# A change to a kernel

A Trainium2 kernel in raw Bass. Each change is traced through the code before it is run; then its result is given, and at the end why.

## The inputs

From the reference program:

~~~python
kernel_name = 'mk_gnn_preln_d2_gnn_r8_5f0a21'
~~~

The reference program's inputs, by name, type and shape:

~~~text
x: float32 [1250, 512]
src: int32 [20000]
dst: int32 [20000]
edge_type_2: int32 [20000]
node_vec1: float32 [1250, 1]
L0_gnn_f_w1: float32 [64, 16]
L0_gnn_f_b1: float32 [16]
L0_gnn_f_w2: float32 [16, 16]
L0_gnn_f_b2: float32 [16]
L0_gnn_s1_w: float32 [4, 16, 512]
L0_gnn_s1_b: float32 [4, 512]
L0_gnn_b1_w: float32 [4, 16, 512]
L0_gnn_b1_b: float32 [4, 512]
L0_gnn_wq: float32 [4, 512, 512]
L0_gnn_bq: float32 [4, 512]
L0_gnn_wk: float32 [4, 512, 512]
L0_gnn_bk: float32 [4, 512]
L0_gnn_wv: float32 [4, 512, 512]
L0_gnn_bv: float32 [4, 512]
L0_gnn_wo: float32 [4, 512, 512]
L0_gnn_bo: float32 [4, 512]
L0_gnn_s2_w: float32 [4, 16, 512]
L0_gnn_s2_b: float32 [4, 512]
L0_gnn_b2_w: float32 [4, 16, 512]
L0_gnn_b2_b: float32 [4, 512]
L0_gnn_m_w1: float32 [4, 512, 512]
L0_gnn_m_b1: float32 [4, 512]
L0_gnn_m_w2: float32 [4, 512, 512]
L0_gnn_m_b2: float32 [4, 512]
L1_gnn_basis1: float32 [30, 512, 512]
L1_gnn_att1: float32 [2, 30]
L1_gnn_gate_w1: float32 [2, 512, 1]
L1_gnn_root1: float32 [512, 512]
L1_gnn_bias1: float32 [512]
L1_gnn_basis2: float32 [30, 512, 512]
L1_gnn_att2: float32 [2, 30]
L1_gnn_gate_w2: float32 [2, 512, 1]
L1_gnn_root2: float32 [512, 512]
L1_gnn_bias2: float32 [512]
~~~

## The kernel

This version passes the check below. Parts that the changes do not touch are left out, as marked.

~~~python
import math
import concourse.bass as bass
from concourse import mybir
from contextlib import ExitStack
def gnn_kernel(nc, x_in, src, dst, edge_type, noise,
               f_w1, f_b1, f_w2, f_b2, s1_w, s1_b, b1_w, b1_b, wq, bq, wk, bk, wv, bv, wo, bo,
               s2_w, s2_b, b2_w, b2_b, m_w1, m_b1, m_w2, m_b2,
               basis1, att1, gate_w1, root1, bias1, basis2, att2, gate_w2, root2, bias2, out,
               edge_table, x_lat, score_bias, adj, rel_w, h_rgcn):
    fp32, f32r, bf16, f16 = mybir.dt.float32, mybir.dt.float32r, mybir.dt.bfloat16, mybir.dt.float16
    i32, i16 = mybir.dt.int32, mybir.dt.int16
    ALU, ACT, AX = mybir.AluOpType, mybir.ActivationFunctionType, mybir.AxisListType
    N, D = x_in.shape
    E = src.shape[0]
    T = 125
    NT = N // T
    W = 2 * T
    NP = N // W
    LAYERS = wq.shape[0]
    C = f_w2.shape[0]
    F2 = f_w1.shape[0]
    H = D // 128
# ... lines 23 to 36 left out
    Q = D // 4
    ctx = ExitStack()
    with ctx:
# ... lines 40 to 42 left out
        ones_r = sb("ones_r", [128, 128], f32r)
# ... lines 44 to 52 left out
        b1_col = sb("b1_col", [128, H])
# ... lines 54 to 64 left out
        END = nc.sbuf_usable_end
        class Map:
            def __init__(self, at):
                self.at = at
            def __call__(self, name, shape, dt=fp32):
                size = 2 if dt in (bf16, f16, i16) else 4
                for n in shape[1:]:
                    size *= n
                t = nc.alloc_sbuf_tensor_at(name, shape, dt, offset=self.at)
                self.at += (size + 31) // 32 * 32
                assert self.at <= END, (name, self.at, END)
                return t
        m = Map(BASE)
# ... lines 78 to 81 left out
        q_raw = m("q_raw", [128, H, N])
# ... lines 83 to 101 stand in the diff
        pT_hi = [m(f"pT_hi{i}", [T, NT, W], f32r) for i in range(2)]
# ... lines 103 to 108 stand in the diff
        w2_hi, w2_lo = m("w2_hi", [128, 4, D], f32r), m("w2_lo", [128, 4, D], f32r)
        bo3, b23 = m("bo3", [128, D], f32r), m("b23", [128, D], f32r)
# ... lines 111 to 128 stand in the diff
        self_term = m("self_term", [T, NT, D])
        wr_hi = [m(f"wr_hi{i}", [128, 4, D], f32r) for i in range(3)]
        wr_lo = [m(f"wr_lo{i}", [128, 4, D], f32r) for i in range(3)]
        RG = m.at
# ... lines 133 to 167 left out
        ph = m("ph", [F2, N])
# ... lines 169 to 196 left out
        PS = ctx.enter_context(nc.psum_tensor("PS", [128, 8, 512], fp32))
        class Signal:
            def __init__(self, name, setup=0, layer=0, unit=1):
                self.sem = ctx.enter_context(nc.semaphore(name))
                self.setup, self.layer, self.unit = setup, layer, unit
# ... lines 202 to 205 left out
        def wait(eng, s, where, i):
            eng.wait_ge(s.sem, value(s, where, i))
# ... lines 208 to 212 left out
        def phase_begins(eng, where, i):
            for s in ENDS:
                wait(eng, s, where, i)
        x_loaded = [Signal(f"x_loaded{i}", (3, 2)[i], (6, 4)[i], 16) for i in range(2)]
# ... lines 217 to 234 stand in the diff
        k_ps = Signal("k_ps", 0, 20)
# ... lines 236 to 259 left out
        wo_ps = Signal("wo_ps", 0, 10)
# ... lines 261 to 268 stand in the diff
        def plain(name):
            return ctx.enter_context(nc.semaphore(name))
        (consts, edges_in, noise_in, fw_in, att_in, sp_passed, bias_cols_ps, table_filled, table_in, h0_ready) = map(plain, (
             "consts", "edges_in", "noise_in", "fw_in", "att_in", "sp_passed", "bias_cols_ps", "table_filled", "table_in", "h0_ready"))
# ... lines 273 to 302 left out
        MLP_GROUPS = [(x_added, 0), (x_added, 1)]
# ... lines 304 to 308 left out
        def bank_of(groups, s, i):
            return 4 + groups.index((s, i)) % 4
# ... lines 311 to 314 left out
        RC = 2 * EC
# ... lines 316 to 319 left out
        def pair_rows(a, p):
# ... lines 321 to 326 stand in the diff
                sp.dma_start(t[0:full, :], a[0:full * EC].rearrange("(p c) -> p c", c=EC)).then_inc(edges_in, 16)
                sp.dma_start(t[full:full + 1, 0:E - full * EC],
                             a[full * EC:E].rearrange("(p c) -> p c", p=1)).then_inc(edges_in, 16)
            sp.dma_start(ph[:], noise.rearrange("n a -> (a n)").partition_broadcast(F2)).then_inc(noise_in, 16)
# ... lines 331 to 350 left out
            for n in range(NL):
# ... lines 352 to 354 left out
                rows = (basis1, basis2)[l].rearrange("b (i q) d -> i b q d", q=Q)
# ... lines 356 to 361 stand in the diff
            for t in range(NT):
                sp.wait_ge(count_t_done, t + 1)
# ... lines 364 to 383 stand in the diff
                for p in range(2):
                    wait(sp, x_stored[p], lay, -1)
# ... lines 386 to 395 stand in the diff
                phase_begins(sp, lay, 0)
                for p in range(NP):
                    for a in range(2):
                        if p >= 2:
# ... lines 400 to 420 stand in the diff
            for l, (root, bias) in enumerate(((root1, bias1), (root2, bias2))):
# ... lines 422 to 426 left out
                sp.dma_start(rb_raw[:], bias.rearrange("(a n) -> a n", a=1)).then_inc(r_small_in, 16)
# ... lines 428 to 529 left out
        def _(pe):
# ... lines 531 to 592 left out
            def mods(lay, ph, p, a, mod):
                i = NP * 2 * ph + 2 * p + a
# ... lines 595 to 601 stand in the diff
                g.then_inc(mod_ps.sem, 1)
            def transposed(lay, ph, p, a, y):
                i = NP * 2 * ph + 2 * p + a
# ... lines 605 to 610 left out
            def columns(bank, c, w_hi, w_lo, x_hi, x_lo, x_lo_ready):
                o = PS[:, bank, 0:W]
                f = slice(128 * c, 128 * (c + 1))
                for k in range(4):
                    pe.matmul(o, w_hi[:, k, f], x_hi[:, k, :], start=(k == 0), stop=False)
                    pe.matmul(o, w_lo[:, k, f], x_hi[:, k, :], start=False, stop=False)
                x_lo_ready()
# ... lines 618 to 631 stand in the diff
                for a in range(2):
                    mods(lay, 0, 0, a, mod3)
                for a in range(2):
                    transposed(lay, 0, 0, a, yt[0])
                for p in range(NP):
                    s = p % 2
                    if p + 1 < NP:
                        mods(lay, 0, p + 1, 0, mod3)
                    wait(pe, yT_hi_done, lay, 2 * p + 1)
# ... lines 641 to 647 stand in the diff
                                lo_ready).then_inc(k_ps.sem, 1)
# ... lines 649 to 655 stand in the diff
                                lo_ready).then_inc(q_ps.sem, 1)
# ... lines 657 to 663 stand in the diff
                        rows(bank_of(QKV_GROUPS, v_lo_done, 2 * p + a), a, yT_hi[s], yT_lo[s], wv_hi, wv_lo,
# ... lines 665 to 713 left out
                def out_proj(p):
                    wait(pe, oT_lo_done, lay, p)
# ... lines 716 to 727 stand in the diff
                    if p + 1 < NP:
# ... lines 729 to 750 stand in the diff
# ... lines 751 to 753 left out
            for l in range(2):
# ... lines 755 to 813 left out
# ... lines 814 to 819 stand in the diff
                act.wait_ge(rank_ps, c + 1)
                act.activation(tot[:].rearrange("p k c -> p (k c)")[:, c * RC:(c + 1) * RC],
                               PS[:, 2 + c % 2, 0:RC], ACT.Copy).then_inc(tot_out, 1)
            act.wait_ge(phase_ready, 1)
            act.activation(ph[:], ph[:], ACT.Sin, scale=2.0 * math.pi).then_inc(sin_done, 1)
            act.wait_ge(z1_ps, 1)
            for j, (c0, cn) in enumerate(CH):
                z = act.activation(z2[:, c0:c0 + cn], PS[0:C, 4 + j, 0:cn], ACT.Exp, bias=fb[:, 2:3], scale=-1.0)
            z.then_inc(z1_exp, 1)
            for n in range(NW):
                l, q0 = divmod(16 * n, Q)
                if n == 8:
                    for p in range(NP):
                        act.wait_ge(h0_ready, p + 1)
                        act.dma_start(pair_rows(x_lat, p), x0[p][:]).then_inc(x_stored[p % 2].sem, 16)
# ... lines 835 to 837 left out
                act.activation(w_out[n % 2][:], PS[:, n % 2, :], ACT.Copy).then_inc(basis_out, 1)
# ... lines 839 to 844 left out
            def group_to_int(it, b, first):
# ... lines 846 to 848 left out
                act.activation(count_add[b][:].rearrange("p (j s) -> p j s", j=3), PS[0:T, 3 * b:3 * b + 3, 0:SB], ACT.Copy)\
# ... lines 850 to 852 left out
            with act.Fori(1, NG // 2) as it:
                for b in range(2):
# ... lines 855 to 860 stand in the diff
                if t >= 2:
                    act.wait_ge(adj_stored[t % 2], 16 * (t // 2))
# ... lines 863 to 868 stand in the diff
                if before:
                    before()
                act.activation(dst_t[:, :, T * a:T * (a + 1)],
# ... lines 872 to 886 stand in the diff
                    for c in range(4):
                        wait(act, k_ps, lay, 4 * p + c)
                        act.activation(k_hi[:, c, cols], PS[:, bank_of(QKV_GROUPS, k_lo_done, 4 * p + c), 0:W],
                                       ACT.Identity, bias=bk_col[:, c:c + 1]).then_inc(k_hi_done.sem, 1)
                    for c in range(4):
                        wait(act, q_ps, lay, 4 * p + c)
                        act.activation(q_raw[:, c, cols], PS[:, bank_of(QKV_GROUPS, q_done, 4 * p + c), 0:W],
                                       ACT.Identity, bias=bq_col[:, c:c + 1]).then_inc(q_done.sem, 1)
                    for a in range(2):
# ... lines 896 to 900 left out
                        act.activation(v_hi[:, 2 * p + a, :], PS[0:T, bank_of(QKV_GROUPS, v_lo_done, 2 * p + a), :],
                                       ACT.Copy).then_inc(v_hi_done.sem, 1)
# ... lines 903 to 952 left out
                def o_high(p):
                    if p >= 2:
                        wait(act, wo_ps, lay, 2 * (p - 2) + 1)
# ... lines 956 to 978 stand in the diff
# ... lines 979 to 982 left out
            for l in range(2):
# ... lines 984 to 986 left out
                for n in range(3):
                    act.wait_ge(r_w_in, 16 * (3 * l + n + 1))
                    act.activation(wr_hi[n][:], w_rawr[:], ACT.Copy).then_inc(r_w_hi, 1)
# ... lines 990 to 1021 left out
        def _(v):
            links = {"setup": 0, "layer": 0, "final": 0}
            def link(ins, where):
                kind = where if isinstance(where, str) else "layer"
                ins.then_inc(chain.sem, 1)
                wait(v, chain, where, links[kind])
                links[kind] += 1
            def norm_stats(where, i, x):
                s = i % 2
                for a in range(2):
                    last = v.bn_stats(bn[0:T, a, :], x[:, a, :])
                link(last, where)
                v.memset(wait_slot[0:1, 0:1], 0.0)
                for a in range(2):
                    last = v.bn_aggr(mv[0:T, s, 2 * a:2 * a + 2], bn[0:T, a, :])
                link(last, where)
                v.tensor_scalar(var_eps[0:T, s, :], mv[0:T, s, 1:4:2], EPS, None, ALU.add).then_inc(var_ready.sem, 1)
            def norm_apply(where, i, x, y):
                s = i % 2
                wait(v, rstd_ready, where, i)
                for a in range(2):
                    last = v.tensor_scalar(y[:, a, :], x[:, a, :], mv[0:T, s, 2 * a:2 * a + 1], rstd[0:T, s, a:a + 1],
                                           ALU.subtract, ALU.mult)
                last.then_inc(x_used.sem, 1)
# ... lines 1046 to 1051 stand in the diff
            v.tensor_copy(payload[:, :, 0], src_i[:])
            link(v.tensor_copy(typ_f[:], typ_i[:]), "setup")
            link(v.tensor_scalar(tile_f[:], dst_f[:], 1.0 / T, 0.5 / T - 0.5, ALU.mult, ALU.add), "setup")
            link(v.tensor_scalar(tile_f[:], tile_f[:], MAGIC, None, ALU.add), "setup")
            link(v.tensor_scalar(tile_f[:], tile_f[:], MAGIC, None, ALU.subtract), "setup")
            v.scalar_tensor_tensor(payload[:, :, 1], tile_f[:], -float(T), dst_f[:], ALU.mult, ALU.add)
            link(v.tensor_scalar(typ_f[:], typ_f[:], 0.0, float(NT), ALU.not_equal, ALU.mult), "setup")
            link(v.tensor_tensor(bucket[:], typ_f[:], tile_f[:], ALU.add), "setup")
# ... lines 1060 to 1064 left out
            link(v.tensor_copy(freq_off[:, 0:1], freq_i[:].bitcast(i32)), "setup")
            link(v.tensor_scalar(freq_off[:, 1:2], freq_off[:, 0:1], F2 / 2 - 0.5, 0.25, ALU.is_gt, ALU.mult), "setup")
            link(v.scalar_tensor_tensor(freq_off[:, 0:1], freq_off[:, 1:2], -2.0 * F2, freq_off[:, 0:1],
                                        ALU.mult, ALU.add), "setup")
            link(v.tensor_scalar(freq_off[:, 0:1], freq_off[:, 0:1], 1.0, 1.0 / 16, ALU.add, ALU.mult), "setup")
            link(v.tensor_scalar(ph[:], ph[:], freq_off[:, 0:1], freq_off[:, 1:2], ALU.mult, ALU.add), "setup")
            link(v.tensor_scalar(ph_int[:], ph[:], MAGIC, None, ALU.add), "setup")
            link(v.tensor_scalar(ph_int[:], ph_int[:], MAGIC, None, ALU.subtract), "setup")
            link(v.tensor_tensor(ph[:], ph[:], ph_int[:], ALU.subtract), "setup")
            v.tensor_scalar(fb[:, 2:3], fb[:, 0:1], -1.0, None, ALU.mult)
            v.tensor_scalar(ph[:], ph[:], 0.4999999, -0.4999999, ALU.min, ALU.max).then_inc(phase_ready, 1)
            for c in range(NRC):
                v.wait_ge(rank_ps, c + 1)
                last = v.tensor_copy(rank[:].rearrange("p k c -> p (k c)")[:, c * RC:(c + 1) * RC], PS[:, c % 2, 0:RC])
# ... lines 1079 to 1086 left out
                link(v.tensor_copy(b_t[:, :, 0:step], a_t[:, :, 0:step]), "setup")
# ... lines 1088 to 1090 left out
            link(v.tensor_tensor(other[:], incl[:], tot[:], ALU.subtract), "setup")
            link(v.tensor_scalar(grp[:], incl[:, :, EC - 1], GE - 1.0, 1.0 / GE, ALU.add, ALU.mult), "setup")
            link(v.tensor_scalar(grp[:], grp[:], 0.5 / GE - 0.5, MAGIC, ALU.add, ALU.add), "setup")
            link(v.tensor_scalar(grp[:], grp[:], MAGIC, None, ALU.subtract), "setup")
            link(v.tensor_reduce(large[:], grp[0:1, :], AX.X, ALU.max), "setup")
# ... lines 1096 to 1100 left out
                link(v.tensor_copy(b_t[:, 0:step], g_t[:, 0:step]), "setup")
# ... lines 1102 to 1105 left out
            link(v.tensor_reduce(group_no[:], group_ge[:], AX.X, ALU.add), "setup")
            v.tensor_scalar(group_tile[:], group_no[:], NB - 1.0, None, ALU.min)
            link(v.tensor_tensor(grp[:], ends[:], grp[:], ALU.subtract), "setup")
            link(v.tensor_scalar(grp[:], grp[:], float(GE), None, ALU.mult), "setup")
            link(v.tensor_tensor(rank[:], rank[:], other[:], ALU.add), "setup")
            link(v.tensor_tensor(rank[:], rank[:], grp[:].unsqueeze(2).to_broadcast([128, NB, EC]), ALU.add), "setup")
            link(v.tensor_tensor(rank[:], rank[:], mask[:], ALU.mult), "setup")
            link(v.tensor_reduce(pos[:], rank[:].rearrange("p k c -> p c k"), AX.X, ALU.add), "setup")
            link(v.tensor_scalar(pos_hi[:], pos[:], 1.0 / 128, 1.0 / 256 - 0.5, ALU.mult, ALU.add), "setup")
            link(v.tensor_scalar(pos_hi[:], pos_hi[:], MAGIC, None, ALU.add), "setup")
            link(v.tensor_scalar(pos_hi[:], pos_hi[:], MAGIC, -(128.0 * TC - 1), ALU.subtract, ALU.mult), "setup")
            link(v.scalar_tensor_tensor(pos[:], pos[:], float(TC), pos_hi[:], ALU.mult, ALU.add), "setup")
            v.tensor_copy(row_i[:], pos[:]).then_inc(rows_ready, 1)
            v.wait_ge(z1_exp, 1)
            link(v.tensor_scalar(z2[:], z2[:], 1.0, None, ALU.add), "setup")
            link(v.reciprocal(z2[:], z2[:]), "setup")
            for j, (c0, cn) in enumerate(CH):
                last = v.scalar_tensor_tensor(z1[:, c0:c0 + cn], PS[0:C, 4 + j, 0:cn], fb[:, 0:1], z2[:, c0:c0 + cn],
# ... lines 1124 to 1134 left out
            for j, (c0, cn) in enumerate(CH):
                v.tensor_scalar(cond3[0:C, c0:c0 + cn], PS[0:C, 4 + j, 0:cn], fb[:, 1:2], None, ALU.add)
                last = v.tensor_scalar(cond3[64:64 + C, c0:c0 + cn], PS[0:C, 4 + j, 0:cn], fb[:, 1:2], None, ALU.add)
            link(last, "setup")
            for j, (c0, cn) in enumerate(CH):
                last = v.scalar_tensor_tensor(cond3[32:32 + C, c0:c0 + cn], PS[0:C, 4 + j, 0:cn], fb[:, 1:2],
# ... lines 1141 to 1147 left out
            def one_hot(it, b, first):
                if not first:
                    v.wait_ge(count_ps, 2 * it + (b - 1))
                for h in range(2):
# ... lines 1152 to 1154 left out
                    last = v.tensor_scalar(src_hot[b][:, h, :], node_no[:],
                                           table[:, bass.ds(4 * it + (2 * b + h), 1), 0:1].rearrange("p a k -> p (a k)"),
                                           None, ALU.is_equal)
                last.then_inc(hot_ready, 1)
# ... lines 1159 to 1169 left out
                    add_group(it - 1, b)
# ... lines 1171 to 1176 stand in the diff
            def add_log(t):
# ... lines 1178 to 1186 left out
            for t in range(NT):
# ... lines 1188 to 1194 left out
                for ps, c0, c1 in ((PS[0:T, k0:k0 + 2, 0:4 * T], 0, 8 * T), (PS[0:T, k0 + 2, 0:2 * T], 8 * T, N)):
# ... lines 1196 to 1198 left out
                    last = v.tensor_scalar(part(cnt1[t % 2]), ps, 1.0, None, ALU.max)
# ... lines 1200 to 1226 stand in the diff
                v.tensor_tensor(y[:, a, :], PS[0:T, 1, :], y[:, a, :], ALU.add).then_inc(y_ready.sem, 1)
            def yT_low(lay, i, a, hi, lo):
                wait(v, yT_hi_done, lay, i)
                n = slice(T * a, T * (a + 1))
                v.tensor_tensor(lo[:, :, n], PS[:, 2 + a, 0:4 * T].rearrange("p (c t) -> p c t", c=4),
                                hi[:, :, n].bitcast(fp32), ALU.subtract).then_inc(yT_lo_done.sem, 1)
            with v.Fori(0, LAYERS) as lay:
# ... lines 1234 to 1236 left out
                for b, col in enumerate((bk_col, bq_col, b1_col)):
                    last = v.tensor_copy(col[:], cols_all[:, b, bass.ds(H * lay, H)])
# ... lines 1239 to 1255 stand in the diff
                    nxt = (p + 1) % 2
                    if p + 1 < NP:
                        wait(v, x_loaded[nxt], lay, (p + 1) // 2)
                        norm_stats(lay, p + 1, xt[nxt])
                        norm_apply(lay, p + 1, xt[nxt], yt[nxt])
# ... lines 1261 to 1271 left out
                    for a in range(2):
                        wait(v, v_hi_done, lay, 2 * p + a)
                        v.tensor_tensor(v_lo[:, 2 * p + a, :], PS[0:T, bank_of(QKV_GROUPS, v_lo_done, 2 * p + a), :],
                                        v_hi[:, 2 * p + a, :].bitcast(fp32), ALU.subtract).then_inc(v_lo_done.sem, 1)
# ... lines 1276 to 1305 left out
                def pT_low(i, a):
# ... lines 1307 to 1312 left out
                    v.tensor_tensor(pT_lo[i % 2][:, 8:10, n], PS[0:T, 5, 0:2 * T].rearrange("p (c t) -> p c t", c=2),
                                    pT_hi[i % 2][:, 8:10, n].bitcast(fp32), ALU.subtract).then_inc(pT_lo_done.sem, 1)
                q_low(0)
                q_low(1)
                for i in range(4 * NP + 1):
                    for a in range(2):
# ... lines 1319 to 1322 left out
                        if i < 4 * NP:
# ... lines 1324 to 1329 stand in the diff
                    wait(v, oT_hi_done, lay, p)
                    v.tensor_tensor(oT_lo[p % 2][:], q_raw[:, :, W * p:W * (p + 1)], oT_hi[p % 2][:].bitcast(fp32),
                                    ALU.subtract).then_inc(oT_lo_done.sem, 1)
                def add_attention(p):
                    x = xm[p % 2]
                    wait(v, x_loaded[p % 2], lay, (3, 2)[p % 2] + p // 2)
                    for a in range(2):
                        wait(v, wo_ps, lay, 2 * p + a)
                        v.tensor_tensor(x[:, a, :], PS[0:T, bank_of(MLP_GROUPS, x_added, 2 * p + a), :], x[:, a, :],
                                        ALU.add).then_inc(x_added.sem, 1)
                    wait(v, x_added, lay, 2 * p + 1)
# ... lines 1341 to 1364 stand in the diff
                        modulate(lay, 2 * NP + 2 * p + 2, 0, ym[(p + 1) % 2])
                    for a in range(2):
                        wait(v, w2_ps, lay, 2 * p + a)
                        x = xm[p % 2]
                        v.tensor_tensor(x[:, a, :], PS[0:T, bank_of(MLP_GROUPS, x_done, 2 * p + a), :], x[:, a, :],
                                        ALU.add).then_inc(x_done.sem, 1)
                        if a == 0 and p + 1 < NP:
                            modulate(lay, 2 * NP + 2 * p + 3, 1, ym[(p + 1) % 2])
# ... lines 1373 to 1378 stand in the diff
                if l:
# ... lines 1380 to 1387 left out
                for n in range(3):
                    v.wait_ge(r_w_hi, 3 * l + n + 1)
                    v.tensor_tensor(wr_lo[n][:], w_rawr[:], wr_hi[n][:].bitcast(fp32), ALU.subtract).then_inc(r_w_lo, 1)
# ... lines 1391 to 1482 left out
~~~

## The check

Each version is built for the chip and then run in the instruction-level simulator with its race detector on. The run must end, and the outputs must be finite and agree with the reference within bounds. A version can fail by a data race, a semaphore race, a deadlock, NaN or inf, wrong values, a read of memory that it has not written, or a refusal by the build. The simulator fills memory that was never written with NaN and refuses most reads of bytes that still belong to an earlier tile.

## Change 1, to the kernel above

~~~diff
--- before.py
+++ after.py
@@ -83,19 +83,24 @@
         SCRATCH0 = m.at
         cond3 = m("cond3", [96, N], f32r)
         SCRATCH = m.at
-        m = Map(SCRATCH)
-        wk_hi, wk_lo = m("wk_hi", [128, 4, D], f32r), m("wk_lo", [128, 4, D], f32r)
-        wq_hi, wq_lo = m("wq_hi", [128, 4, D], f32r), m("wq_lo", [128, 4, D], f32r)
-        wv_hi, wv_lo = m("wv_hi", [128, 4, D], f32r), m("wv_lo", [128, 4, D], f32r)
+        TOP = END // 64 * 64 - 5 * 4 * D * 2
+        m = Map(TOP)
         w_raw = m("w_raw", [128, 4, D])
         mod3 = [m("scale3", [96, D], f32r), m("bias3", [96, D], f32r)]
         mod_raw = [m("scale_raw", [17, D]), m("bias_raw", [17, D])]
+        x_first = m("x_first", [T, 2, D])
+        m = Map(TOP - 2 * 4 * 4 * D)
+        wk_hi, wk_lo = m("wk_hi", [128, 4, D], f32r), m("wk_lo", [128, 4, D], f32r)
+        m = Map(SCRATCH)
+        wq_hi, wq_lo = m("wq_hi", [128, 4, D], f32r), m("wq_lo", [128, 4, D], f32r)
+        wv_hi, wv_lo = m("wv_hi", [128, 4, D], f32r), m("wv_lo", [128, 4, D], f32r)
         bv3 = m("bv3", [128, D], f32r)
         bv_raw = m("bv_raw", [1, D])
-        xt = [m(f"xt{i}", [T, 2, D]) for i in range(2)]
+        xt = [x_first, m("xt1", [T, 2, D])]
         yt = [m(f"yt{i}", [T, 2, D]) for i in range(2)]
         yT_hi = [m(f"yT_hi{i}", [128, 4, W], f32r) for i in range(2)]
         yT_lo = [m(f"yT_lo{i}", [128, 4, W], f32r) for i in range(2)]
+        assert m.at <= TOP - 2 * 4 * 4 * D
         m = Map(SCRATCH)
         q_hi = m("q_hi", [128, H, W], f32r)
         q_lo = m("q_lo", [128, H, W], f32r)
@@ -103,6 +108,7 @@
         pT_lo = [m(f"pT_lo{i}", [T, NT, W], f32r) for i in range(2)]
         prob = [m(f"prob{i}", [T, SW]) for i in range(3)]
         sbias = [[m(f"sbias{i}{a}", [T, SW]) for a in range(2)] for i in range(2)]
+        assert m.at <= TOP
         m = Map(BASE)
         wo_hi, wo_lo = m("wo_hi", [128, 4, D], f32r), m("wo_lo", [128, 4, D], f32r)
         w1_hi, w1_lo = m("w1_hi", [128, 4, D], f32r), m("w1_lo", [128, 4, D], f32r)
@@ -111,18 +117,16 @@
         row_raw = m("row_raw", [1, 2, D])
         assert m.at <= SCRATCH0 - 20000
         m = Map(SCRATCH)
-        w_raw3 = m("w_raw3", [128, 4, D])
-        mod3b = [m("scale3b", [96, D], f32r), m("bias3b", [96, D], f32r)]
-        mod_rawb = [m("scale_rawb", [17, D]), m("bias_rawb", [17, D])]
         oT_hi = [m(f"oT_hi{i}", [128, 4, W], f32r) for i in range(2)]
         oT_lo = [m(f"oT_lo{i}", [128, 4, W], f32r) for i in range(2)]
-        xm = [m(f"xm{i}", [T, 2, D]) for i in range(2)]
+        xm = [x_first, m("xm1", [T, 2, D])]
         ym = [m(f"ym{i}", [T, 2, D]) for i in range(2)]
         zT_hi = m("zT_hi", [128, 4, W], f32r)
         zT_lo = m("zT_lo", [128, 4, W], f32r)
         hT = m("hT", [128, 4, W])
         hT_hi = m("hT_hi", [128, 4, W], f32r)
         hT_lo = m("hT_lo", [128, 4, W], f32r)
+        assert m.at <= TOP - 2 * 4 * 4 * D
         m = Map(BASE)
         msg_hi = [m(f"msg_hi{r}", [T, NT, D], f32r) for r in range(R)]
         msg_lo = [m(f"msg_lo{r}", [T, NT, D], f32r) for r in range(R)]
@@ -217,18 +221,18 @@
         var_ready = Signal("var_ready", 5, 10)
         rstd_ready = Signal("rstd_ready", 5, 10)
         x_used = Signal("x_used", 5, 10)
-        chain = Signal("chain", 57, 91)
+        chain = Signal("chain", 58, 89)
         const_ready = Signal("const_ready")
-        mod_raw_in = Signal("mod_raw_in", 0, 2, 64)
-        mod_ready = Signal("mod_ready", 0, 2)
+        mod_raw_in = Signal("mod_raw_in", 1, 2, 64)
+        mod_ready = Signal("mod_ready", 1, 2)
         mod_ps = Signal("mod_ps", 0, 20)
         y_ready = Signal("y_ready", 0, 20)
         yT_ps = Signal("yT_ps", 0, 20)
         yT_hi_done = Signal("yT_hi_done", 0, 20)
         yT_lo_done = Signal("yT_lo_done", 0, 20)
-        w_in = Signal("w_in", 0, 6, 16)
-        w_hi_done = Signal("w_hi_done", 0, 6)
-        w_lo_done = Signal("w_lo_done", 0, 6)
+        w_in = Signal("w_in", 2, 6, 16)
+        w_hi_done = Signal("w_hi_done", 1, 6)
+        w_lo_done = Signal("w_lo_done", 1, 6)
         cols_ready = Signal("cols_ready", 0, 1)
         rows_in = Signal("rows_in", 0, 3, 16)
         rows_ready_l = Signal("rows_ready_l", 0, 2)
@@ -261,8 +265,7 @@
         x_added = Signal("x_added", 0, 10)
         w1_ps = Signal("w1_ps", 0, 20)
         h_done = Signal("h_done", 0, 20)
-        h_hi_done = Signal("h_hi_done", 0, 5)
-        h_lo_done = Signal("h_lo_done", 0, 5)
+        h_lo_done = Signal("h_lo_done", 0, 20)
         w2_ps = Signal("w2_ps", 0, 10)
         x_done = Signal("x_done", 0, 10)
         x_stored = [Signal(f"x_stored{i}", (3, 2)[i], (3, 2)[i], 16) for i in range(2)]
@@ -321,6 +324,17 @@
             return a[W * p:W * (p + 1), :].rearrange("(a t) d -> t a d", t=T)
         @block.sync
         def _(sp):
+            def load_mods(where, index, pair):
+                for t, (w, b) in zip(mod_raw, pair):
+                    sp.dma_start(t[0:C, :], w[bass.ds(index, 1), :, :].rearrange("a p d -> (a p) d"))\
+                        .then_inc(mod_raw_in.sem, 16)
+                    sp.dma_start(t[C:C + 1, :], b[bass.ds(index, 1), :]).then_inc(mod_raw_in.sem, 16)
+            def load_w(where, index, w, n):
+                if n or not isinstance(where, str):
+                    wait(sp, w_lo_done, where, n - (1 if isinstance(where, str) else 2))
+                    sp.sem_inc(sp_passed, 1)
+                sp.dma_start(w_raw[:], w[bass.ds(index, 1), :, :].rearrange("a (c p) d -> p (a c) d", p=128))\
+                    .then_inc(w_in.sem, 16)
             sp.wait_ge(edge_pads, 3)
             full = E // EC
             for t, a in ((src_i, src), (dst_i, dst), (typ_i, edge_type)):
@@ -356,6 +370,8 @@
                 for ii in range(4):
                     sp.dma_start(basis_t[n % 3][ii * B:(ii + 1) * B, :, :], rows[ii, :, q0:q0 + QL, :])\
                         .then_inc(basis_in[n % 3], 16)
+            load_mods("setup", 0, ((s1_w, s1_b), (b1_w, b1_b)))
+            load_w("setup", 0, wk, 0)
             sp.wait_ge(scattered, 16 * EC)
             sp.dma_start(table[:].rearrange("p c k -> p (c k)"),
                          edge_table.rearrange("(p c) k -> p (c k)", c=TC)).then_inc(table_in, 16)
@@ -364,20 +380,10 @@
                 sp.dma_start(adj[t, :, :, :], count_t[t % 2][:]).then_inc(adj_stored[t % 2], 16)
                 sp.wait_ge(sbias_ready, t + 1)
                 sp.dma_start(score_bias[t, :, :], cnt0[t % 2][:]).then_inc(sbias_stored[t % 2], 16)
+            load_w("setup", 0, wq, 1)
             for i in range(2):
                 sp.wait_ge(sbias_stored[i], 16 * NT // 2)
             with sp.Fori(0, LAYERS) as lay:
-                def load_mods(tiles, pair):
-                    for t, (w, b) in zip(tiles, pair):
-                        sp.dma_start(t[0:C, :], w[bass.ds(lay, 1), :, :].rearrange("a p d -> (a p) d"))\
-                            .then_inc(mod_raw_in.sem, 16)
-                        sp.dma_start(t[C:C + 1, :], b[bass.ds(lay, 1), :]).then_inc(mod_raw_in.sem, 16)
-                def load_w(tile, w, n):
-                    if n % 3:
-                        wait(sp, w_lo_done, lay, n - 1)
-                        sp.sem_inc(sp_passed, 1)
-                    sp.dma_start(tile[:], w[bass.ds(lay, 1), :, :].rearrange("a (c p) d -> p (a c) d", p=128))\
-                        .then_inc(w_in.sem, 16)
                 def load_x(tiles, p):
                     sp.dma_start(tiles[p % 2][:], pair_rows(x_lat, p)).then_inc(x_loaded[p % 2].sem, 16)
                 phase_begins(sp, lay, -1)
@@ -386,10 +392,8 @@
                     sp.sem_inc(sp_passed, 1)
                 for p in range(2):
                     load_x(xt, p)
-                load_mods(mod_raw, ((s1_w, s1_b), (b1_w, b1_b)))
                 sp.dma_start(bv_raw[:], bv[bass.ds(lay, 1), :]).then_inc(rows_in.sem, 16)
-                for n, w in enumerate((wk, wq, wv)):
-                    load_w(w_raw, w, n)
+                load_w(lay, lay, wv, 2)
                 for p in range(2, NP):
                     wait(sp, x_used, lay, p - 2)
                     load_x(xt, p)
@@ -400,21 +404,30 @@
                             wait(sp, masked, lay, 8 * (p - 2) + 6 + a)
                         sp.dma_start(sbias[p % 2][a][:], score_bias[2 * p + a, :, :])\
                             .then_inc(sbias_in[2 * (p % 2) + a].sem, 16)
+                    if p == 1:
+                        load_x(xm, 0)
+                        wait(sp, mod_ready, lay, -1)
+                        sp.sem_inc(sp_passed, 1)
+                        load_mods(lay, lay, ((s2_w, s2_b), (b2_w, b2_b)))
+                        load_w(lay, lay, wo, 3)
                 phase_begins(sp, lay, 1)
                 sp.dma_start(row_raw[0:1, 0, :], bo[bass.ds(lay, 1), :]).then_inc(rows_in.sem, 16)
                 sp.dma_start(row_raw[0:1, 1, :], m_b2[bass.ds(lay, 1), :]).then_inc(rows_in.sem, 16)
-                load_w(w_raw3, wo, 3)
-                load_x(xm, 0)
                 load_x(xm, 1)
-                load_mods(mod_rawb, ((s2_w, s2_b), (b2_w, b2_b)))
-                load_w(w_raw3, m_w1, 4)
-                load_w(w_raw3, m_w2, 5)
+                load_w(lay, lay, m_w1, 4)
+                load_w(lay, lay, m_w2, 5)
+                following = (lay + 1) % LAYERS
+                wait(sp, mod_ready, lay, 0)
+                sp.sem_inc(sp_passed, 1)
+                load_mods(lay, following, ((s1_w, s1_b), (b1_w, b1_b)))
+                load_w(lay, following, wk, 6)
                 for p in range(NP):
                     wait(sp, x_done, lay, 2 * p + 1)
                     sp.dma_start(pair_rows(x_lat, p), xm[p % 2][:]).then_inc(x_stored[p % 2].sem, 16)
                     if p + 2 < NP:
                         wait(sp, x_stored[p % 2], lay, p // 2)
                         load_x(xm, p + 2)
+                load_w(lay, following, wq, 7)
             phase_begins(sp, "final", -1)
             wait(sp, x_stored[0], "final", -1)
             wait(sp, x_stored[1], "final", -1)
@@ -595,7 +608,7 @@
                 if i % 10:
                     wait(pe, y_ready, lay, i - 1)
                 else:
-                    wait(pe, mod_ready, lay, ph)
+                    wait(pe, mod_ready, lay, ph - 1)
                 nodes = cond3[:, W * p + T * a:W * p + T * (a + 1)]
                 for b in range(2):
                     g = pe.matmul(PS[0:T, b, :], nodes, mod[b][:], start=True, stop=True)
@@ -618,14 +631,19 @@
                 for k in range(4):
                     g = pe.matmul(o, w_hi[:, k, f], x_lo[:, k, :], start=False, stop=(k == 3))
                 return g
-            def rows(bank, a, x_hi, x_lo, w_hi, w_lo, row3):
+            def rows(bank, a, x_hi, x_lo, w_hi, w_lo, row3, before=None):
                 o = PS[0:T, bank, :]
                 n = slice(T * a, T * (a + 1))
-                g = pe.matmul(o, ones_r[:, 0:T], row3[:], start=True, stop=False) if row3 is not None else None
                 for k in range(4):
-                    pe.matmul(o, x_hi[:, k, n], w_hi[:, k, :], start=(row3 is None and k == 0), stop=False)
+                    if before:
+                        before(k)
+                    pe.matmul(o, x_hi[:, k, n], w_hi[:, k, :], start=(k == 0), stop=False)
                     pe.matmul(o, x_hi[:, k, n], w_lo[:, k, :], start=False, stop=False)
-                    g = pe.matmul(o, x_lo[:, k, n], w_hi[:, k, :], start=False, stop=(k == 3))
+                    g = pe.matmul(o, x_lo[:, k, n], w_hi[:, k, :], start=False, stop=(row3 is None and k == 3))
+                if row3 is not None:
+                    if before:
+                        before(4)
+                    g = pe.matmul(o, ones_r[:, 0:T], row3[:], start=False, stop=True)
                 return g
             with pe.Fori(0, LAYERS) as lay:
                 phase_begins(pe, lay, -1)
@@ -641,7 +659,7 @@
                     def lo_ready():
                         wait(pe, yT_lo_done, lay, 2 * p + 1)
                     if p == 0:
-                        wait(pe, w_lo_done, lay, 0)
+                        wait(pe, w_lo_done, lay, 0 - 1)
                     for c in range(4):
                         bank_free(pe, QKV_GROUPS, k_lo_done, 4 * p + c, lay)
                         columns(bank_of(QKV_GROUPS, k_lo_done, 4 * p + c), c, wk_hi, wk_lo, yT_hi[s], yT_lo[s],
@@ -649,7 +667,7 @@
                     if p + 1 < NP:
                         mods(lay, 0, p + 1, 1, mod3)
                     if p == 0:
-                        wait(pe, w_lo_done, lay, 1)
+                        wait(pe, w_lo_done, lay, 1 - 1)
                     for c in range(4):
                         bank_free(pe, QKV_GROUPS, q_done, 4 * p + c, lay)
                         columns(bank_of(QKV_GROUPS, q_done, 4 * p + c), c, wq_hi, wq_lo, yT_hi[s], yT_lo[s],
@@ -657,7 +675,7 @@
                     if p + 1 < NP:
                         transposed(lay, 0, p + 1, 0, yt[(p + 1) % 2])
                     if p == 0:
-                        wait(pe, w_lo_done, lay, 2)
+                        wait(pe, w_lo_done, lay, 2 - 1)
                         wait(pe, rows_ready_l, lay, 0)
                     for a in range(2):
                         bank_free(pe, QKV_GROUPS, v_lo_done, 2 * p + a, lay)
@@ -716,12 +734,12 @@
                     for a in range(2):
                         bank_free(pe, MLP_GROUPS, x_added, 2 * p + a, lay)
                         rows(bank_of(MLP_GROUPS, x_added, 2 * p + a), a, oT_hi[p % 2], oT_lo[p % 2], wo_hi, wo_lo,
-                             bo3).then_inc(wo_ps.sem, 1)
-                wait(pe, w_lo_done, lay, 3)
-                wait(pe, rows_ready_l, lay, 1)
+                             bo3, lambda k: wait(pe, rows_ready_l, lay, 1) if p == a == 0 and k == 4 else None)\
+                            .then_inc(wo_ps.sem, 1)
+                wait(pe, w_lo_done, lay, 3 - 1)
                 out_proj(0)
                 for a in range(2):
-                    mods(lay, 1, 0, a, mod3b)
+                    mods(lay, 1, 0, a, mod3)
                 for a in range(2):
                     transposed(lay, 1, 0, a, ym[0])
                 for p in range(NP):
@@ -729,22 +747,22 @@
                         out_proj(p + 1)
                     wait(pe, yT_hi_done, lay, 2 * NP + 2 * p + 1)
                     if p == 0:
-                        wait(pe, w_lo_done, lay, 4)
+                        wait(pe, w_lo_done, lay, 4 - 1)
                     for c in range(4):
                         bank_free(pe, MLP_GROUPS, h_done, 4 * p + c, lay)
                         columns(bank_of(MLP_GROUPS, h_done, 4 * p + c), c, w1_hi, w1_lo, zT_hi, zT_lo,
                                 lambda: wait(pe, yT_lo_done, lay, 2 * NP + 2 * p + 1)).then_inc(w1_ps.sem, 1)
                     if p + 1 < NP:
-                        mods(lay, 1, p + 1, 0, mod3b)
+                        mods(lay, 1, p + 1, 0, mod3)
                     if p == 0:
-                        wait(pe, w_lo_done, lay, 5)
-                    wait(pe, h_lo_done, lay, p)
+                        wait(pe, w_lo_done, lay, 5 - 1)
                     for a in range(2):
                         bank_free(pe, MLP_GROUPS, x_done, 2 * p + a, lay)
-                        rows(bank_of(MLP_GROUPS, x_done, 2 * p + a), a, hT_hi, hT_lo, w2_hi, w2_lo,
-                             b23).then_inc(w2_ps.sem, 1)
+                        rows(bank_of(MLP_GROUPS, x_done, 2 * p + a), a, hT_hi, hT_lo, w2_hi, w2_lo, b23,
+                             lambda k: wait(pe, h_lo_done, lay, 4 * p + k) if a == 0 and k < 4 else None)\
+                            .then_inc(w2_ps.sem, 1)
                         if a == 0 and p + 1 < NP:
-                            mods(lay, 1, p + 1, 1, mod3b)
+                            mods(lay, 1, p + 1, 1, mod3)
                     if p + 1 < NP:
                         for a in range(2):
                             transposed(lay, 1, p + 1, a, ym[(p + 1) % 2])
@@ -814,6 +832,9 @@
                 pe.drain().then_inc(r_end[0], 1)
         @block.scalar
         def _(act):
+            def w_high(where, hi, n):
+                wait(act, w_in, where, n - (0 if isinstance(where, str) else 2))
+                act.activation(hi[:], w_raw[:], ACT.Copy).then_inc(w_hi_done.sem, 1)
             for p in range(NP):
                 act.dma_start(x0[p][:], pair_rows(x_in, p)).then_inc(x_loaded[p % 2].sem, 16)
             for c in range(NRC):
@@ -855,6 +876,8 @@
                     group_to_int(it, b, False)
             for i in range(2):
                 act.wait_ge(w_stored[i], 16 * NW)
+            wait(act, x_stored[0], "setup", (NP + 1) // 2 - 1)
+            wait(act, x_stored[1], "setup", NP // 2 - 1)
             act.drain().then_inc(act_end.sem, 1)
             phase_begins(act, "setup", 1)
             for t in range(NT):
@@ -863,6 +886,8 @@
                 act.activation(count_t[t % 2][:], count[:, :, T * t:T * (t + 1)], ACT.Copy).then_inc(count_t_done, 1)
                 act.wait_ge(cnt1_ready, t + 1)
                 act.activation(cnt1[t % 2][:, 0:N], cnt1[t % 2][:, 0:N], ACT.Ln).then_inc(ln_done, 1)
+                if t == 3:
+                    w_high("setup", wk_hi, 0)
             act.drain().then_inc(act_end.sem, 1)
             def yT_high(lay, i, a, dst_t, before=None):
                 wait(act, yT_ps, lay, i)
@@ -872,15 +897,11 @@
                                PS[:, 2 + a, 0:4 * T].rearrange("p (c t) -> p c t", c=4), ACT.Copy)\
                     .then_inc(yT_hi_done.sem, 1)
             with act.Fori(0, LAYERS) as lay:
-                def w_high(hi, raw, n):
-                    wait(act, w_in, lay, n)
-                    act.activation(hi[:], raw[:], ACT.Copy).then_inc(w_hi_done.sem, 1)
                 phase_begins(act, lay, -1)
-                w_high(wk_hi, w_raw, 0)
                 yT_high(lay, 0, 0, yT_hi[0])
                 yT_high(lay, 1, 1, yT_hi[0])
-                w_high(wq_hi, w_raw, 1)
-                w_high(wv_hi, w_raw, 2)
+                w_high(lay, wq_hi, 1)
+                w_high(lay, wv_hi, 2)
                 wait(act, cols_ready, lay, 0)
                 for p in range(NP):
                     cols = slice(W * p, W * (p + 1))
@@ -956,23 +977,24 @@
                     act.activation(oT_hi[p % 2][:], q_raw[:, :, W * p:W * (p + 1)], ACT.Copy)\
                         .then_inc(oT_hi_done.sem, 1)
                 o_high(0)
-                w_high(wo_hi, w_raw3, 3)
+                w_high(lay, wo_hi, 3)
                 o_high(1)
-                w_high(w1_hi, w_raw3, 4)
+                w_high(lay, w1_hi, 4)
                 for a in range(2):
                     yT_high(lay, 2 * NP + a, a, zT_hi)
-                w_high(w2_hi, w_raw3, 5)
+                w_high(lay, w2_hi, 5)
                 for p in range(NP):
                     for c in range(4):
                         wait(act, w1_ps, lay, 4 * p + c)
-                        if p and c == 0:
-                            wait(act, h_lo_done, lay, p - 1)
-                        act.activation(hT[:, c, :], PS[:, bank_of(MLP_GROUPS, h_done, 4 * p + c), 0:W],
-                                       ACT.Relu, bias=b1_col[:, c:c + 1]).then_inc(h_done.sem, 1)
-                    wait(act, h_done, lay, 4 * p + 3)
-                    if p:
-                        wait(act, w2_ps, lay, 2 * p - 1)
-                    act.activation(hT_hi[:], hT[:], ACT.Copy).then_inc(h_hi_done.sem, 1)
+                        if p:
+                            wait(act, h_lo_done, lay, 4 * (p - 1) + c)
+                            if c == 0:
+                                wait(act, w2_ps, lay, 2 * p - 1)
+                        h = PS[:, bank_of(MLP_GROUPS, h_done, 4 * p + c), 0:W]
+                        act.activation(hT[:, c, :], h, ACT.Relu, bias=b1_col[:, c:c + 1])
+                        act.activation(hT_hi[:, c, :], h, ACT.Relu, bias=b1_col[:, c:c + 1]).then_inc(h_done.sem, 1)
+                    if p == 2:
+                        w_high(lay, wk_hi, 6)
                     if p + 2 < NP:
                         o_high(p + 2)
                     if p + 1 < NP:
@@ -1046,6 +1068,8 @@
                 wait(v, x_used, where, i)
             v.memset(cond3[:].bitcast(fp32), 1.0)
             v.memset(ones_r[:].bitcast(fp32), 1.0)
+            for b in range(2):
+                v.memset(mod3[b][:].bitcast(fp32), 0.0)
             v.wait_ge(edges_in, 96)
             v.wait_ge(consts, 8)
             v.tensor_copy(dst_f[:], dst_i[:])
@@ -1171,6 +1195,18 @@
             for b in range(2):
                 add_group(NG // 2 - 1, b)
             v.drain().then_inc(dve_end.sem, 1)
+            def split_mods(lay, ph, mod=mod3, raw=mod_raw):
+                wait(v, mod_raw_in, lay, ph)
+                for b in range(2):
+                    v.tensor_copy(mod[b][32:32 + C, :], raw[b][0:C, :])
+                    last = v.tensor_copy(mod[b][0:C + 1, :], raw[b][:])
+                link(last, lay)
+                for b in range(2):
+                    last = v.tensor_tensor(mod[b][64:64 + C + 1, :], raw[b][:], mod[b][0:C + 1, :].bitcast(fp32), ALU.subtract)
+                last.then_inc(mod_ready.sem, 1)
+            def w_low(where, lo, hi, n):
+                wait(v, w_hi_done, where, n - (0 if isinstance(where, str) else 1))
+                v.tensor_tensor(lo[:], w_raw[:], hi[:].bitcast(fp32), ALU.subtract).then_inc(w_lo_done.sem, 1)
             phase_begins(v, "setup", 1)
             for i in range(2):
                 v.memset(cnt0[i][:, N:SW], NONE)
@@ -1200,27 +1236,16 @@
                 last.then_inc(cnt1_ready, 1)
                 if t:
                     add_log(t - 1)
+                if t == 4:
+                    w_low("setup", wk_lo, wk_hi, 0)
+                if t == 6:
+                    split_mods("setup", 0)
             add_log(NT - 1)
             v.drain().then_inc(dve_end.sem, 1)
-            def split_mods(lay, ph, mod, raw):
-                for b in range(2):
-                    last = v.memset(mod[b][:].bitcast(fp32), 0.0)
-                link(last, lay)
-                wait(v, mod_raw_in, lay, ph)
-                for b in range(2):
-                    v.tensor_copy(mod[b][32:32 + C, :], raw[b][0:C, :])
-                    last = v.tensor_copy(mod[b][0:C + 1, :], raw[b][:])
-                link(last, lay)
-                for b in range(2):
-                    last = v.tensor_tensor(mod[b][64:64 + C + 1, :], raw[b][:], mod[b][0:C + 1, :].bitcast(fp32), ALU.subtract)
-                last.then_inc(mod_ready.sem, 1)
             def split_row(where, row3, raw):
                 link(v.memset(row3[:].bitcast(fp32), 0.0), where)
                 link(v.tensor_copy(row3[0:1, :], raw), where)
                 return v.tensor_tensor(row3[32:33, :], raw, row3[0:1, :].bitcast(fp32), ALU.subtract)
-            def w_low(lay, lo, hi, raw, n):
-                wait(v, w_hi_done, lay, n)
-                v.tensor_tensor(lo[:], raw[:], hi[:].bitcast(fp32), ALU.subtract).then_inc(w_lo_done.sem, 1)
             def modulate(lay, i, a, y):
                 wait(v, mod_ps, lay, i)
                 link(v.scalar_tensor_tensor(y[:, a, :], PS[0:T, 0, :], 1.0, y[:, a, :], ALU.add, ALU.mult), lay)
@@ -1239,17 +1264,15 @@
                 last.then_inc(cols_ready.sem, 1)
                 wait(v, x_loaded[0], lay, 0)
                 norm_stats(lay, 0, xt[0])
-                split_mods(lay, 0, mod3, mod_raw)
                 norm_apply(lay, 0, xt[0], yt[0])
                 for a in range(2):
                     modulate(lay, a, a, yt[0])
-                w_low(lay, wk_lo, wk_hi, w_raw, 0)
                 for a in range(2):
                     yT_low(lay, a, a, yT_hi[0], yT_lo[0])
                 wait(v, rows_in, lay, 0)
                 split_row(lay, bv3, bv_raw[:]).then_inc(rows_ready_l.sem, 1)
-                w_low(lay, wq_lo, wq_hi, w_raw, 1)
-                w_low(lay, wv_lo, wv_hi, w_raw, 2)
+                w_low(lay, wq_lo, wq_hi, 1)
+                w_low(lay, wv_lo, wv_hi, 2)
                 wait(v, cols_ready, lay, 0)
                 for p in range(NP):
                     cols = slice(W * p, W * (p + 1))
@@ -1324,6 +1347,8 @@
                             inverse(i, a)
                         if a == 0 and 2 <= i + 1 < 4 * NP:
                             q_low(i + 1)
+                    if i == 4:
+                        split_mods(lay, 0)
                 v.drain().then_inc(dve_end.sem, 1)
                 phase_begins(v, lay, 1)
                 def o_low(p):
@@ -1341,24 +1366,25 @@
                     norm_stats(lay, NP + p, x)
                     norm_apply(lay, NP + p, x, ym[p % 2])
                 o_low(0)
-                w_low(lay, wo_lo, wo_hi, w_raw3, 3)
+                w_low(lay, wo_lo, wo_hi, 3)
                 wait(v, rows_in, lay, 2)
                 link(split_row(lay, bo3, row_raw[0:1, 0, :]), lay)
                 split_row(lay, b23, row_raw[0:1, 1, :]).then_inc(rows_ready_l.sem, 1)
                 o_low(1)
-                split_mods(lay, 1, mod3b, mod_rawb)
                 add_attention(0)
                 for a in range(2):
                     modulate(lay, 2 * NP + a, a, ym[0])
-                w_low(lay, w1_lo, w1_hi, w_raw3, 4)
+                w_low(lay, w1_lo, w1_hi, 4)
                 for a in range(2):
                     yT_low(lay, 2 * NP + a, a, zT_hi, zT_lo)
-                w_low(lay, w2_lo, w2_hi, w_raw3, 5)
+                w_low(lay, w2_lo, w2_hi, 5)
                 for p in range(NP):
                     if p + 1 < NP:
                         add_attention(p + 1)
-                    wait(v, h_hi_done, lay, p)
-                    v.tensor_tensor(hT_lo[:], hT[:], hT_hi[:].bitcast(fp32), ALU.subtract).then_inc(h_lo_done.sem, 1)
+                    for c in range(4):
+                        wait(v, h_done, lay, 4 * p + c)
+                        v.tensor_tensor(hT_lo[:, c, :], hT[:, c, :], hT_hi[:, c, :].bitcast(fp32), ALU.subtract)\
+                            .then_inc(h_lo_done.sem, 1)
                     if p + 2 < NP:
                         o_low(p + 2)
                     if p + 1 < NP:
@@ -1373,6 +1399,10 @@
                     if p + 1 < NP:
                         for a in range(2):
                             yT_low(lay, 2 * NP + 2 * p + 2 + a, a, zT_hi, zT_lo)
+                    if p == NP - 2:
+                        w_low(lay, wk_lo, wk_hi, 6)
+                        wait(v, mod_ps, lay, 4 * NP - 1)
+                        split_mods(lay, 1)
                 v.drain().then_inc(dve_end.sem, 1)
             phase_begins(v, "final", -1)
             for l in range(2):
~~~

### Trace

1. Hunks in order.
- Map: `TOP` band holds `w_raw`, `mod3`, `mod_raw`, `x_first`; `wk_hi/lo` sit just below it; `xt[0]` and `xm[0]` both become `x_first`; the MLP copies `w_raw3`, `mod3b`, `mod_rawb` go.
- Signals: `chain` 58/89, `mod_raw_in` and `mod_ready` setup 1, `w_in` setup 2, `w_hi_done`/`w_lo_done` setup 1, `h_lo_done` 20, `h_hi_done` removed.
- SP: `load_mods` and `load_w` gain setup calls, an attention call at p==1, and calls for `following`.
- PE: wait indices shift by one; `rows` puts its bias row last and takes `before`.
- ACT: setup `x_stored` waits, `w_high` at setup t==3 and MLP p==2, two Relus per chunk.
- DVE: `mod3` zeroed once, `w_low`/`split_mods` in setup, attention and MLP, `hT_lo` by chunk.

2. Band sizes. Four K chunks and `H = D // 128` give D=512; slices `8:10` give NT=10, N=1250, W=250, NP=5. The band holds w_raw 8192, mod3 4096, mod_raw 4096, x_first 4096, in all 20480. `5*4*D*2` is 20480, so it ends at or below END. `wk_hi`+`wk_lo` are 16384 = `2*4*4*D` and end exactly at TOP.

3. Does another layer tile cover the band? QKV from SCRATCH takes 32768+2048+2048+4096+8192+16000 = 65152, MLP takes 48288, and each asserts an end at or below TOP-16384. Attention may cover `wk_*` but asserts an end at or below TOP. BASE and SW are left out, so the attention total cannot be formed; the assert guards it. Setup and final maps are also left out, so their overlap with the band cannot be read.

4. `w_in` counts. Setup loads wk (1) and wq (2). Layer 0 loads wv (3), wo (4), w1 (5), w2 (6), wk (7), wq (8), six per layer. `w_high(lay, wq_hi, 1)` waits index -1, value 2 loads, which is wq. n=2 waits 3, n=6 waits 7. Layer 1 n=1 waits 8. All match.

5. `w_hi_done` and `w_lo_done`. Setup gives one (wk), the layer six (n=1..6). `w_low` n=1 waits index 0, value 2, correct. PE `0 - 1` waits value 1+6*lay, wk's low part. `load_w` n=2 waits index 0 (wq low), n=3 index 1 (wv low), n=7 index 5 (wk low). Setup n=1 waits setup index 0. So `w_raw` is never overwritten before both readers finish, and one load at a time feeds `w_in`; the hazard of two DMAs sharing a semaphore does not arise.

6. Modulation weights. Four DMAs of 16 make 64. Setup is 1, s2 is 2, following s1 is 3; the next layer starts at 3 = 1+2. `split_mods(lay,0)` waits 2, `split_mods(lay,1)` waits 3. PE waits `ph - 1`: ph 0 gives 1+2*lay, ph 1 gives 2+2*lay. SP reloads raw after `mod_ready` -1 and then 0. Each closes on the preceding split.

7. Is `mod3` overwritten under PE? The attention split follows the phase wait, so the phase-0 mods are finished. The MLP split follows `wait(v, mod_ps, lay, 4 * NP - 1)`, index 19, the last of `NP*2*ph+2p+a` (10+8+1). That matmul is issued at PE p=3, and DVE already waits on it in `modulate(...+3)` at p=3, so no new cycle. Rows between 17 and 31 stay zero from the one memset, since splits write only 0:17, 32:48, 64:81; rows at 48 and beyond 81 likewise.

8. `chain`: one link is dropped per split and one setup split is added. Setup 57+1=58; layer 91-4+2=89. Agreement. The early memset reaches the setup split through many links and the `dve_end` drain.

9. `x_first`. `load_x(xm, 0)` comes after `phase_begins(sp, lay, 0)`, so DVE is done with `xt[0]`. The x_loaded[0] order remains xt 0,2,4, then xm 0,2,4, and add_attention waits 3+p//2. The next layer's xt[0] load overwrites the last xm[0]; the wait on `x_stored[p]`, lay, -1 stands before it.

10. Hidden layer chunks. ACT p=0: c waits `w1_ps`, writes hT and hT_hi from the same bank, increments h_done on the second. p≥1: waits h_lo_done 4(p-1)+c, and w2_ps 2p-1 at c=0, so PE has finished hT_hi and hT_lo of p-1. DVE waits h_done 4p+c and subtracts; it inherits the PE order through ACT. Totals are 20 each. PE waits 4p+k before chunk k for a=0; a=1 follows in order.

11. `rows`: k=0 starts and the bias matmul stops the group. In out_proj the bias wait fires at p=a=0, k=4, after which `b23` is also ready because it carries the increment. Bias-last only reorders an fp32 sum. Without a bias, `stop` falls on k==3.

12. Deadlock in MLP. SP: w1 needs wo low; w2 needs w1 low; wk needs w2 low, all before the store loop. ACT p=2 needs the wk load, whose needs are met before DVE's p loop. DVE p=3 needs ACT's p=2 copy. SP then loads wq after the stores, and it needs wk low. No loop. In setup, ACT t=3 copies wk, DVE t=4 subtracts, SP waits only after its t loop. In QKV, wv waits wq low; of SP's DMAs in the layer that needs `xt[0]` and `bv`, both issued before wv, and the wq load was issued before the layer. In attention, DVE i=4 needs loads issued at SP p=1, before any `masked` wait. These all drain.

13. Setup stores: ACT waits index 2 for x_stored[0] (three stores) and index 1 for x_stored[1] (two). Both are complete counts issued earlier at n==8.

14. What remains in flight? In the last layer `load_w(lay, following, wq, 7)` is issued and no printed final wait is on that `w_in`; the phase ends wait on engines, and SP waits only `x_stored`. The Trainium skill's DMA page says order comes only from the completion semaphore. If a final tile covers TOP..TOP+8192 and is written before that load is known complete, that is a data race. The tiles after `RG` are left out, so no overlap is shown. `following` itself wraps to 0, within bounds.

15. Weighing. Every printed count, reuse and wait order closes. The riskiest new access is the unwaited last wq load into `w_raw`, whose harm depends on unseen final tiles; next is the early wk copy in setup, ordered by phase 1 and the added `x_stored` waits. Forecast: the version is expected to pass, with a data race as the main alternative.

Verdict before the run: it passes the check (chance of passing: 60 in 100).

### Result

The version passed the check.

## Why change 1 passed

A near version failed with a data race:

~~~text
RaceCondition: Single-core race (core 0)
WRITE(wk_hi_61) without proper synchronization with prior op READ(x02_184) that updates x_stored0 to 32, but this WRITE only waited on x_stored0 >= 0. The prior op is SDMA packets on HWDGE queue of Activation (qActDynamicHW) engines 0,1,2,3,4 (#23 on engine 0).
Prior Instruction I-7991 : ACT DMACopy wait:S[h0_ready]>=3 out=[dt.float32@x_lat_set+256000:[[512, 125], [64000, 2], [1, 512]]] in=[dt.float32@x02_184_set:[[1024, 125], [512, 2], [1, 512]]] queue=qActDynamicHW mode=Copy oob_is_err=True cce_op=AluOpType.bypass single_packet=False ant_dge_precooked=True  update:S[x_stored0]+=16
[cut]
~~~

From that version to this one:

~~~diff
--- before.py
+++ after.py
@@ -877,4 +877,6 @@
             for i in range(2):
                 act.wait_ge(w_stored[i], 16 * NW)
+            wait(act, x_stored[0], "setup", (NP + 1) // 2 - 1)
+            wait(act, x_stored[1], "setup", NP // 2 - 1)
             act.drain().then_inc(act_end.sem, 1)
             phase_begins(act, "setup", 1)
~~~

The place that breaks most easily is the early copy `w_high("setup", wk_hi, 0)` at `t == 3`. The near version's message names the WRITE to `wk_hi_61` and I-7991, the DMA that stores `x02_184` to `x_lat` and raises `x_stored0` to 32, while the WRITE had waited only for `x_stored0 >= 0`. So `wk_hi`, now placed just below `TOP`, likely shares bytes with that `x0` tile; its address is left out.

ACT issues the store itself, but issue order does not finish a DMA's read. The DMA skill page makes the full completion count the ordering an author has.

The two added waits supply it. `(NP + 1) // 2 - 1` is index 2, three stores or 48 on `x_stored[0]`; `NP // 2 - 1` is index 1, two stores or 32 on `x_stored[1]`. They precede `act.drain().then_inc(act_end.sem, 1)`, so they come before ACT's copy and, through `phase_begins`, before the phase-1 work of other engines.

Before change 1 the first `wk_hi` write was in the layer loop. There it waited for `w_in`, whose load SP issued after `wait(sp, x_stored[p], lay, -1)`.

On a chip. No chip run of this version is shown, and a pass in the simulator leaves that open.

The trace in hindsight. The forecast was right. Step 13 decided it by counting three and two stores, and step 15 tied those waits to "the early wk copy in setup"; neither named the `x0` tile as the bytes at stake. Step 15 ranked the last wq load first, which the near version's run does not bear out. Steps 3 and 14 rested on left-out setup and final maps. The pass settles their doubt for the checker: the detector reported no conflict from the unwaited last load into `w_raw`, nor from the early setup loads. Why the final tiles are safe is not printed.

To carry over. When the first write of a tile is moved into an earlier phase, check every DMA that still reads tiles at that address, and find what orders the write after that read, such as a wait for its full completion count; for a DMA that ACT issues and a write by ACT compute, as here, ACT's program order or drain does not replace that wait.
